# A change to a kernel

A Trainium2 kernel in raw Bass. Each change is traced through the code before it is run; then its result is given, and at the end why.

## The inputs

From the reference program:

~~~python
kernel_name = 'mk_prb_d1_jaxref_r8_68d156'
~~~

The reference program's inputs, by name, type and shape:

~~~text
L0_attn_x: float32 [8, 512, 128]
L0_attn_Wq: float32 [128, 128]
L0_attn_Wv: float32 [128, 128]
L0_attn_Wc: float32 [128, 128]
L0_attn_identity: float32 [128]
L0_attn_W_lh: float32 [128, 128]
L0_attn_W_rh: float32 [128, 128]
L0_ffn_theta: float32 [128, 128]
L0_ffn_phi: float32 [128, 128]
L0_ffn_theta_noise: float32 [128, 128]
L0_ffn_phi_noise: float32 [128, 128]
~~~

## The kernel

This version passes the check below.

~~~python
from contextlib import ExitStack
import math
import concourse.bass as bass
from concourse import mybir
ALU = mybir.AluOpType
ACT = mybir.ActivationFunctionType
F32 = mybir.dt.float32
I32 = mybir.dt.int32
BF16 = mybir.dt.bfloat16
AX = mybir.AxisListType
LN_EPS = 1e-5
RMS_EPS = 1e-6
NORM_EPS = 1e-8
POLAR_ITERS = 12
STEPS = 16
WARM = 4
TOL = 2e-5
FIRST = 4
GUESSES = WARM - 1
TWO_PI_A = 6.28125
TWO_PI_B = 0.0019350051879882812
TWO_PI_C = 2.0 * math.pi - TWO_PI_A - TWO_PI_B
ROUND = 12582912.0
SIN_MAX = 3.1415925
LN_ITER = 1
def bass_layer(nc, x, Wq, Wv, Wc, identity, W_lh, W_rh, theta, phi, theta_noise, phi_noise, out):
    B, T, C = x.shape
    P = C
    NCHUNK = T // STEPS
    GROUPS = B * NCHUNK // P
    GB = B // GROUPS
    TILES = GROUPS * STEPS
    GW = GROUPS * P
    BANK = 512
    BT = BANK // P
    BATCHES = TILES // BT
    XQ = 4
    QS = STEPS // XQ
    FFN_PASSES = 2
    FC = P // FFN_PASSES
    F0 = FIRST * GROUPS
    assert P == 128 and GROUPS == 2 and GB * NCHUNK == P and WARM == FFN_PASSES + 2 and F0 % BT == 0
    DVE_PROJ = [("u", t) for t in range(F0 + BT, TILES)] + [("u", t) for t in range(BT)]
    ACT_PROJ = [("u", t) for t in range(BT, F0)]
    V0 = TILES - F0 - len(ACT_PROJ)
    ACT_PROJ += [("v", t) for t in range(V0)]
    DVE_PROJ += [("v", t) for t in range(V0, TILES)]
    OUT_BATCHES = [(t, BT) for t in range(0, TILES - BT, BT)] + [(t, BT // 2) for t in range(TILES - BT, TILES, BT // 2)]
    BATCH_OF = [(b, t - first, n) for b, (first, n) in enumerate(OUT_BATCHES) for t in range(first, first + n)]
    ctx = ExitStack()
    with ctx:
        def sb(name, shape, dt=F32):
            return ctx.enter_context(nc.sbuf_tensor(name, shape, dt))
        def sem(name):
            return ctx.enter_context(nc.semaphore(name))
        bank = [ctx.enter_context(nc.psum_tensor(f"bank{i}", [P, BANK], F32)) for i in range(8)]
        X = sb("X", [P, GROUPS, STEPS, C])
        XN = sb("XN", [P, GROUPS, STEPS, C])
        XF = sb("XF", [P, GROUPS, STEPS, C])
        OUT = sb("OUT", [P, GROUPS, STEPS, C])
        XNT = sb("XNT", [P, STEPS * GW])
        UT = sb("UT", [P, STEPS * GW])
        VT = sb("VT", [P, STEPS * GW])
        WT = sb("WT", [P, STEPS * GW])
        RT = sb("RT", [P, STEPS * GW])
        EDGE = [sb(f"EDGE{g}", [P, GB, NCHUNK + 1]) for g in range(GROUPS)]
        EDGE_R = [sb(f"EDGE_R{g}", [P, GB, NCHUNK + 1]) for g in range(GROUPS)]
        EDGE_RI = [sb(f"EDGE_RI{g}", [P, GB, NCHUNK + 1]) for g in range(GROUPS)]
        START = [sb(f"START{g}", [P, P]) for g in range(GROUPS)]
        SQ = [sb(f"SQ{g}", [P, P]) for g in range(GROUPS)]
        MIX = [sb(f"MIX{g}", [P, P]) for g in range(GROUPS)]
        Q = [sb(f"Q{g}", [P, P]) for g in range(GROUPS)]
        SQ16 = [sb(f"SQ16_{g}", [P, P], BF16) for g in range(GROUPS)]
        Q16 = [sb(f"Q16_{g}", [P, P], BF16) for g in range(GROUPS)]
        MEAN16 = sb("MEAN16", [P, P], BF16)
        EPS_MEAN16 = sb("EPS_MEAN16", [P, P], BF16)
        ONES16 = sb("ONES16", [P, P], BF16)
        DIFF = [sb(f"DIFF{g}", [P, P]) for g in range(GROUPS)]
        STATS = sb("STATS", [P, TILES, 6])
        MV = sb("MV", [P, TILES, 2])
        SD = sb("SD", [P, TILES])
        RSTD = sb("RSTD", [P, TILES])
        SHIFT = sb("SHIFT", [P, TILES])
        WQ = sb("WQ", [P, P])
        WV = sb("WV", [P, P])
        WC = sb("WC", [P, P])
        WVT = sb("WVT", [P, P])
        WCT = sb("WCT", [P, P])
        MT = sb("MT", [P, P])
        WP = [sb(f"WP{m}", [P, P]) for m in range(2)]
        PX = [sb(f"PX{m}", [P, P]) for m in range(2)]
        PXT = [[sb(f"PXT{m}_{par}", [P, P]) for m in range(2)] for par in range(2)]
        PP = [sb(f"PP{m}", [P, P]) for m in range(2)]
        SSW = sb("SSW", [P, 2])
        NRM = sb("NRM", [P, 2])
        NRE = sb("NRE", [P, 2])
        NRI = sb("NRI", [P, 2])
        ROOT_OF_ONE = sb("ROOT_OF_ONE", [P, 2])
        H0 = sb("H0", [P, 1])
        IDENT = sb("IDENT", [P, P])
        IDENT15 = sb("IDENT15", [P, P])
        ONES_WIDE = sb("ONES_WIDE", [P, BANK])
        ONES = ONES_WIDE[:, 0:P]
        MEAN = sb("MEAN", [P, P])
        EPS_MEAN = sb("EPS_MEAN", [P, P])
        EPS_LN = sb("EPS_LN", [P, 1])
        ANG = sb("ANG", [P, 2, P])
        NOISE = sb("NOISE", [P, 2, P])
        TURN = sb("TURN", [P, 2, P])
        CS = sb("CS", [P, FFN_PASSES, 2, FC])
        RPACK = [sb(f"RPACK{i}", [P, P]) for i in range(2)]
        FSQ = sb("FSQ", [P, 2, 2 * FC])
        FS = sb("FS", [P, 2, FC])
        FR = sb("FR", [P, 2, FC])
        PV = sb("PV", [P, 2, P])
        RINV = sb("RINV", [P, TILES])
        SAMES = sb("SAMES", [1, P])
        SAME = sb("SAME", [1, 1])
        FLAG = sb("FLAG", [1, 2], I32)
        x_view = x.rearrange("(g b) (k j) c -> g (b k) j c", g=GROUPS, j=STEPS)
        out_view = out.rearrange("(g b) (k j) c -> g (b k) j c", g=GROUPS, j=STEPS)
        names = """wp_loaded w_loaded h0_loaded ang_loaded ones_ready consts_ready ident_ready id15_ready
            polar_ss polar_tot polar_nrm polar_inv polar_nre wp_transposed w_transposed wt_copied
            gram_done pp_done next_done px_copied
            stats_done mv_done sd_done rstd_done shift_done xn_dve xn_act xn_pool xt_done xt_copied mt_done mt_copied
            u_done u_copied v_done v_copied ang_sum turn_a turn_b turn_c turn_d cs_done
            ffn_done ffn_sq ffn_sum ffn_root xf_done h0_placed edge_init start_saved
            pv_done pack_init pack_done rt_done rinv_done y_done out_done
            same_done same_tot same_row flag_ready stored""".split()
        S = {n: sem(n) for n in names}
        x_loaded = [sem(f"x_loaded{q}") for q in range(XQ)]
        w_ready = [sem(f"w_ready{g}") for g in range(GROUPS)]
        y_ready = [sem(f"y_ready{g}") for g in range(GROUPS)]
        m_ready = [sem(f"m_ready{g}") for g in range(GROUPS)]
        sq_ready = [sem(f"sq_ready{g}") for g in range(GROUPS)]
        q_ready = [sem(f"q_ready{g}") for g in range(GROUPS)]
        s_ready = [sem(f"s_ready{g}") for g in range(GROUPS)]
        r_ready = [sem(f"r_ready{g}") for g in range(GROUPS)]
        ri_ready = [sem(f"ri_ready{g}") for g in range(GROUPS)]
        pxt_copied = [sem(f"pxt_copied{m}") for m in range(2)]
        same = [sem(f"same{g}") for g in range(GROUPS)]
        OT = PXT[POLAR_ITERS % 2]
        GRAM, NEXT, NEXTT, PRE = bank[0:2], bank[2:4], bank[4:6], bank[6:8]
        Y, SUM, SIDE, ROW_R = bank[0:2], bank[2:4], bank[4:6], bank[6:8]
        def cols(j, g):
            return slice(j * GW + g * P, j * GW + (g + 1) * P)
        def split(ap):
            return ap.rearrange("p (b k) -> p b k", b=GB)
        def edge_new(buf):
            return buf[:, :, 1:NCHUNK + 1]
        def edge_old(buf):
            return buf[:, :, 0:NCHUNK]
        def r_of(j, g):
            return edge_new(EDGE_R[g]) if j == STEPS - 1 else split(RT[:, cols(j, g)])
        def r_before(j, g):
            return r_of(j - 1, g) if j else edge_old(EDGE_R[g])
        def state(j, g):
            return edge_new(EDGE[g]) if j == STEPS - 1 else split(WT[:, cols(j, g)])
        def guess_start(j, g):
            return split(UT[:, cols(j, g)])
        LAGS = 7
        START_AT = (3, 6)
        OUT_AT = (WARM - 1) * TILES
        def done(p, j):
            return p * STEPS + j - FIRST
        def passes(eng, one_pass):
            for p in range(WARM):
                one_pass(p, F0 if p == 0 else 0, p * TILES, 0)
        def more_passes(eng, one_pass):
            eng.wait_ge(S["flag_ready"], 1)
            more = eng.value_load(FLAG[0:1, 0:1], min_val=0, max_val=1)
            with eng.If(more > 0):
                with eng.Fori(WARM, NCHUNK - 1 + GUESSES) as p:
                    one_pass(p, 0, None, 0)
                one_pass(NCHUNK - 1 + GUESSES, 0, OUT_AT, 1)
            eng.end_ifs()
        def slots(n0, at):
            for n in range(n0, TILES + (LAGS if at == OUT_AT else 0)):
                yield n, *divmod(n, GROUPS)
        def side_slot(at, n):
            return -1 if at is None else at + n
        def guess(at):
            return at is not None and at < OUT_AT
        def renewed(at):
            return at is None or at > TILES
        def ri_count(p):
            return p - 1
        def low(at):
            return at is not None and at < 2 * TILES
        def ffn_item(slot, again):
            k = slot - TILES
            return k if 0 <= k < FFN_PASSES * TILES and not again else None
        def out_item(slot, again):
            m = slot - OUT_AT
            return (m, again * TILES + m) if 0 <= m < TILES else (None, None)
        def batch(m, again):
            b, i, n = BATCH_OF[m]
            return again * len(OUT_BATCHES) + b, i, n
        def y_bank(b):
            return (SIDE[0], SIDE[1], ROW_R[1])[b % 3]
        def proj(kind):
            return (MT, UT) if kind == "u" else (WVT, VT)
        block = ctx.enter_context(nc.Block())
        @block.sync
        def _(sp):
            sp.dma_start(WP[0][:, :], W_lh).then_inc(S["wp_loaded"], 16)
            for q in range(XQ):
                for g in range(GROUPS):
                    sp.dma_start(X[:, g, q * QS:(q + 1) * QS, :],
                                 x_view[g, :, q * QS:(q + 1) * QS, :]).then_inc(x_loaded[q], 16)
                if q == 0:
                    for src, dst in ((Wv, WV), (Wc, WC), (Wq, WQ)):
                        sp.dma_start(dst[:, :], src).then_inc(S["w_loaded"], 16)
            def store(t):
                for j in range(QS, STEPS + 1, QS):
                    sp.wait_ge(S["out_done"], t * TILES + j * GROUPS)
                    for g in range(GROUPS):
                        sp.dma_start(out_view[g, :, j - QS:j, :],
                                     OUT[:, g, j - QS:j, :]).then_inc(S["stored"], 16)
                sp.wait_ge(S["stored"], 16 * (t + 1) * XQ * GROUPS)
            store(0)
            sp.wait_ge(S["flag_ready"], 1)
            more = sp.value_load(FLAG[0:1, 0:1], min_val=0, max_val=1)
            with sp.If(more > 0):
                store(1)
            sp.end_ifs()
        @block.gpsimd
        def _(pool):
            pool.memset(IDENT[:, :], 0.0).then_inc(S["ident_ready"], 1)
            pool.wait_ge(S["ident_ready"], 1)
            pool.affine_select(out=IDENT[:, :], in_=IDENT[:, :], compare_op=ALU.not_equal, fill=1.0, base=0,
                               pattern=[[-1, P]], channel_multiplier=1).then_inc(S["ident_ready"], 1)
            for src, dst in ((theta, ANG[:, 0, :]), (phi, ANG[:, 1, :]),
                             (theta_noise, NOISE[:, 0, :]), (phi_noise, NOISE[:, 1, :])):
                pool.dma_start(dst, src).then_inc(S["ang_loaded"], 16)
            pool.dma_start(H0[:, :], identity.rearrange("(c a) -> c a", a=1)).then_inc(S["h0_loaded"], 16)
            for b in range(BATCHES):
                t = b * BT + 3
                j, g = divmod(t, GROUPS)
                pool.wait_ge(S["rstd_done"], b + 1)
                pool.tensor_scalar(XN[:, g, j, :], X[:, g, j, :], MV[:, t, 0:1], RSTD[:, t:t + 1],
                                   ALU.subtract, ALU.mult).then_inc(S["xn_pool"], 1)
            def one_pass(p, n0, at, again):
                if at == OUT_AT:
                    pool.wait_ge(S["v_copied"], len(ACT_PROJ))
                    pool.wait_ge(S["u_copied"], len(DVE_PROJ) + 1)
                for n, j, g in slots(n0, at):
                    if n in START_AT and at == OUT_AT and not again:
                        e = START_AT.index(n)
                        pool.wait_ge(ri_ready[e], ri_count(p))
                        pool.tensor_tensor(split(START[e][:, :]), edge_new(EDGE[e]), edge_new(EDGE_RI[e]),
                                           ALU.mult).then_inc(S["start_saved"], 1)
                    k = ffn_item(side_slot(at, n) - 4, again)
                    if k is not None:
                        pool.wait_ge(S["ffn_root"], k + 1)
                        h, mj, mg = k // TILES, k % TILES // GROUPS, k % GROUPS
                        pool.tensor_tensor(XF[:, mg, mj, h * FC:(h + 1) * FC], X[:, mg, mj, h * FC:(h + 1) * FC],
                                           FR[:, k % 2, :], ALU.add).then_inc(S["xf_done"], 1)
                    m, k = out_item(side_slot(at, n), again)
                    if m is not None:
                        pool.wait_ge(w_ready[g], done(p, j) + 1)
                        if k >= 2:
                            pool.wait_ge(S["y_done"], k - 1)
                        pool.tensor_tensor(split(PV[:, n % 2, :]), split(VT[:, cols(j, g)]), state(j, g),
                                           ALU.mult).then_inc(S["pv_done"], 1)
                    if n < TILES:
                        pool.wait_ge(r_ready[g], done(p, j) + 1)
                        r = r_of(j, g) if j < STEPS - 1 or at == OUT_AT else edge_old(EDGE_R[g])
                        pool.tensor_tensor(split((Q16 if guess(at) else Q)[g][:, :]), r, r,
                                           ALU.mult).then_inc(q_ready[g], 1)
            passes(pool, one_pass)
            more_passes(pool, one_pass)
        @block.scalar
        def _(act):
            act.dma_start(WP[1][:, :], W_rh).then_inc(S["wp_loaded"], 16)
            act.wait_ge(S["ones_ready"], 1)
            act.activation(ROOT_OF_ONE[:, 0:1], ONES_WIDE[:, 0:1], ACT.Sqrt)
            act.wait_ge(S["polar_tot"], 1)
            act.activation(NRM[:, :], PRE[0][:, 0:2], ACT.Sqrt).then_inc(S["polar_nrm"], 1)
            for it in range(POLAR_ITERS):
                if it < POLAR_ITERS - 1:
                    for m in range(2):
                        act.wait_ge(S["next_done"], it * 4 + m + 1)
                        act.copy(PX[m][:, :], NEXT[m][:, 0:P]).then_inc(S["px_copied"], 1)
                    act.wait_ge(S["next_done"], it * 4 + 4)
                    act.copy(PXT[(it + 1) % 2][1][:, :], NEXTT[1][:, 0:P]).then_inc(pxt_copied[1], 1)
                b = it - LN_ITER - 1
                if 0 <= b < BATCHES:
                    act.wait_ge(S["mv_done"], (b + 1) * BT)
                    act.activation(SD[:, b * BT:(b + 1) * BT], MV[:, b * BT:(b + 1) * BT, 1:2], ACT.Sqrt,
                                   bias=EPS_LN[:, :]).then_inc(S["sd_done"], 1)
                b = it - LN_ITER - 2
                if 0 <= b < BATCHES:
                    act.wait_ge(S["shift_done"], b + 1)
                    for t in range(b * BT + 1, b * BT + 3):
                        j, g = divmod(t, GROUPS)
                        act.activation(XN[:, g, j, :], X[:, g, j, :], ACT.Identity, bias=SHIFT[:, t:t + 1],
                                       scale=RSTD[:, t:t + 1]).then_inc(S["xn_act"], 1)
                b = it - LN_ITER - 3
                if 0 <= b < BATCHES:
                    act.wait_ge(S["xt_done"], b + 1)
                    act.copy(XNT[:, b * BANK:(b + 1) * BANK], PRE[b % 2][:, :]).then_inc(S["xt_copied"], 1)
                if it == POLAR_ITERS - 2:
                    act.wait_ge(S["turn_d"], 1)
                    for a in range(2):
                        act.activation(CS[:, :, a, :], ANG[:, a, :].rearrange("p (h c) -> p h c", h=FFN_PASSES),
                                       ACT.Sin).then_inc(S["cs_done"], 1)
            act.activation(ROOT_OF_ONE[:, 1:2], ONES_WIDE[:, 0:1], ACT.Sqrt)
            def side_work(p, slot, again):
                k = slot - 1 - F0
                if 0 <= k < len(ACT_PROJ):
                    kind, t = ACT_PROJ[k]
                    act.wait_ge(S["v_done"], k + 1)
                    act.copy(proj(kind)[1][:, t * P:(t + 1) * P], SIDE[k % 2][:, 0:P]).then_inc(S["v_copied"], 1)
                k = ffn_item(slot - 1, again)
                if k is not None:
                    act.wait_ge(S["ffn_done"], k + 1)
                    if k >= 2:
                        act.wait_ge(S["ffn_sum"], k - 1)
                    act.activation(FSQ[:, k % 2, :], SIDE[k % 2][:, 0:2 * FC], ACT.Square).then_inc(S["ffn_sq"], 1)
                k = ffn_item(slot - 3, again)
                if k is not None:
                    act.wait_ge(S["ffn_sum"], k + 1)
                    if k >= 2:
                        act.wait_ge(S["xf_done"], k - 1)
                    act.activation(FR[:, k % 2, :], FS[:, k % 2, :], ACT.Sqrt).then_inc(S["ffn_root"], 1)
                m, k = out_item(slot - 1, again)
                if m is not None:
                    b, i, _ = batch(m, again)
                    mj, mg = divmod(m, GROUPS)
                    act.wait_ge(r_ready[mg], done(p, mj) + 1)
                    if i == 0 and b >= 2:
                        act.wait_ge(S["rt_done"], b - 1)
                    act.copy(split(RPACK[b % 2][32 * i:32 * i + 1, :]),
                             r_of(mj, mg)[32 * i:32 * i + 1, :, :]).then_inc(S["pack_done"], 1)
            def one_pass(p, n0, at, again):
                for n, j, g in slots(n0, at):
                    if n < TILES:
                        act.wait_ge(w_ready[g], done(p, j) + 1)
                        act.activation(split((SQ16 if low(at) else SQ)[g][:, :]),
                                       guess_start(j, g) if at == 0 and j == FIRST else state(j, g),
                                       ACT.Square).then_inc(sq_ready[g], 1)
                    side_work(p, side_slot(at, n), again)
                    if n < TILES:
                        act.wait_ge(s_ready[g], done(p, j) + 1)
                        act.activation(r_of(j, g), split(SUM[g][:, 0:P]), ACT.Sqrt).then_inc(r_ready[g], 1)
            passes(act, one_pass)
            more_passes(act, one_pass)
        @block.vector
        def _(dve):
            dve.memset(ONES_WIDE[:, :], 1.0).then_inc(S["ones_ready"], 1)
            dve.memset(MEAN[:, :], 1.0 / C).then_inc(S["consts_ready"], 1)
            dve.memset(EPS_MEAN[:, :], RMS_EPS / C).then_inc(S["consts_ready"], 1)
            dve.memset(EPS_LN[:, :], LN_EPS).then_inc(S["consts_ready"], 1)
            dve.memset(MEAN16[:, :], 1.0 / C).then_inc(S["consts_ready"], 1)
            dve.memset(EPS_MEAN16[:, :], RMS_EPS / C).then_inc(S["consts_ready"], 1)
            dve.memset(ONES16[:, :], 1.0).then_inc(S["consts_ready"], 1)
            for g in range(GROUPS):
                dve.memset(EDGE[g][:, :, :], 0.0).then_inc(S["edge_init"], 1)
                dve.memset(EDGE_R[g][:, :, :], 1.0).then_inc(S["edge_init"], 1)
                dve.memset(EDGE_RI[g][:, :, :], 1.0).then_inc(S["edge_init"], 1)
                dve.memset(RPACK[g][:, :], 0.0).then_inc(S["pack_init"], 1)
            dve.wait_ge(S["ident_ready"], 2)
            dve.tensor_scalar(IDENT15[:, :], IDENT[:, :], 1.5, None, ALU.mult).then_inc(S["id15_ready"], 1)
            dve.wait_ge(S["wp_loaded"], 2 * 16)
            for m in range(2):
                dve.tensor_tensor_reduce(out=PP[m][:, :], in0=WP[m][:, :], in1=WP[m][:, :], scale=1.0, scalar=0.0,
                                         op0=ALU.mult, op1=ALU.add,
                                         accum_out=SSW[:, m:m + 1]).then_inc(S["polar_ss"], 1)
            dve.wait_ge(S["polar_nrm"], 1)
            dve.tensor_scalar(NRE[:, :], NRM[:, :], NORM_EPS, None, ALU.add).then_inc(S["polar_nre"], 1)
            dve.wait_ge(S["polar_nre"], 1)
            dve.reciprocal(NRI[:, :], NRE[:, :]).then_inc(S["polar_inv"], 1)
            dve.wait_ge(S["polar_inv"], 1)
            dve.wait_ge(S["wp_transposed"], 1)
            for m in range(2):
                dve.tensor_scalar(PX[m][:, :], WP[m][:, :], NRI[:, m:m + 1], None,
                                  ALU.mult).then_inc(S["px_copied"], 1)
            for m in range(2):
                dve.tensor_scalar(PXT[0][m][:, :], PRE[1][:, m * P:(m + 1) * P], NRI[:, m:m + 1], None,
                                  ALU.mult).then_inc(pxt_copied[m], 1)
            def angles_sum():
                dve.wait_ge(S["ang_loaded"], 4 * 16)
                dve.tensor_tensor(ANG[:, :, :], ANG[:, :, :], NOISE[:, :, :], ALU.add).then_inc(S["ang_sum"], 1)
            def angles_shifted():
                dve.wait_ge(S["ang_sum"], 1)
                dve.tensor_scalar(ANG[:, 0, :], ANG[:, 0, :], math.pi / 2, None, ALU.add).then_inc(S["ang_sum"], 1)
            def turns():
                dve.wait_ge(S["ang_sum"], 2)
                dve.tensor_scalar(TURN[:, :, :], ANG[:, :, :], 0.5 / math.pi, ROUND, ALU.mult,
                                  ALU.add).then_inc(S["turn_a"], 1)
            def turns_rounded():
                dve.wait_ge(S["turn_a"], 1)
                dve.tensor_scalar(TURN[:, :, :], TURN[:, :, :], ROUND, None, ALU.subtract).then_inc(S["turn_b"], 1)
            def turns_off(n, part):
                dve.wait_ge(S["turn_b"], 1)
                if n:
                    dve.wait_ge(S["turn_c"], n)
                dve.scalar_tensor_tensor(out=ANG[:, :, :], in0=TURN[:, :, :], scalar=-part, in1=ANG[:, :, :],
                                         op0=ALU.mult, op1=ALU.add).then_inc(S["turn_c"], 1)
            def angles_clipped():
                dve.wait_ge(S["turn_c"], 3)
                dve.tensor_scalar(ANG[:, :, :], ANG[:, :, :], SIN_MAX, -SIN_MAX, ALU.min,
                                  ALU.max).then_inc(S["turn_d"], 1)
            def place_h0():
                dve.wait_ge(S["h0_loaded"], 16)
                dve.wait_ge(S["edge_init"], 3 * GROUPS)
                for g in range(GROUPS):
                    dve.tensor_scalar(EDGE[g][:, :, 0:1], EDGE[g][:, :, 0:1], H0[:, 0:1], None,
                                      ALU.add).then_inc(S["h0_placed"], 1)
            def weights_transposed():
                dve.wait_ge(S["w_transposed"], 1)
                dve.tensor_copy(WVT[:, :], PRE[1][:, 2 * P:3 * P]).then_inc(S["wt_copied"], 1)
                dve.tensor_copy(WCT[:, :], PRE[1][:, 3 * P:4 * P]).then_inc(S["wt_copied"], 1)
            def row_stats(b, tiles):
                if 0 <= b < BATCHES:
                    dve.wait_ge(x_loaded[b * BT // GROUPS // QS], 16 * GROUPS)
                    for t in range(b * BT, (b + 1) * BT)[tiles]:
                        j, g = divmod(t, GROUPS)
                        dve.bn_stats(STATS[:, t, :], X[:, g, j, :]).then_inc(S["stats_done"], 1)
            def row_mean_var(b):
                if 0 <= b < BATCHES:
                    for t in range(b * BT, (b + 1) * BT):
                        dve.wait_ge(S["stats_done"], t + 1)
                        dve.bn_aggr(MV[:, t, :], STATS[:, t, :]).then_inc(S["mv_done"], 1)
            def row_rstd(b):
                if 0 <= b < BATCHES:
                    dve.wait_ge(S["sd_done"], b + 1)
                    dve.reciprocal(RSTD[:, b * BT:(b + 1) * BT],
                                   SD[:, b * BT:(b + 1) * BT]).then_inc(S["rstd_done"], 1)
            def rows_normalised(b):
                if 0 <= b < BATCHES:
                    dve.wait_ge(S["rstd_done"], b + 1)
                    t = b * BT + 1
                    dve.scalar_tensor_tensor(out=SHIFT[:, t:t + 2], in0=MV[:, t:t + 2, 0], scalar=-1.0,
                                             in1=RSTD[:, t:t + 2], op0=ALU.mult,
                                             op1=ALU.mult).then_inc(S["shift_done"], 1)
                    t = b * BT
                    j, g = divmod(t, GROUPS)
                    dve.tensor_scalar(XN[:, g, j, :], X[:, g, j, :], MV[:, t, 0:1], RSTD[:, t:t + 1],
                                      ALU.subtract, ALU.mult).then_inc(S["xn_dve"], 1)
            dve.wait_ge(S["id15_ready"], 1)
            for it in range(POLAR_ITERS):
                for m in range(2):
                    dve.wait_ge(S["gram_done"], it * 2 + m + 1)
                    dve.scalar_tensor_tensor(out=PP[m][:, :], in0=GRAM[m][:, 0:P], scalar=-0.5,
                                             in1=IDENT15[:, :], op0=ALU.mult, op1=ALU.add).then_inc(S["pp_done"], 1)
                if it == 1:
                    weights_transposed()
                if it == 2:
                    angles_shifted()
                if it == POLAR_ITERS - 3:
                    turns_rounded()
                if it == POLAR_ITERS - 2:
                    turns_off(2, TWO_PI_C)
                row_rstd(it - LN_ITER - 2)
                row_mean_var(it - LN_ITER - 1)
                rows_normalised(it - LN_ITER - 2)
                row_stats(it - LN_ITER, slice(0, 1))
                for m in range(2):
                    last = it == POLAR_ITERS - 1
                    if m == 0 or last:
                        dve.wait_ge(S["next_done"], it * 4 + (m + 1 if last else m + 3))
                        dve.tensor_copy(PXT[(it + 1) % 2][m][:, :],
                                        NEXTT[m][:, 0:P]).then_inc(pxt_copied[m], 1)
                if it == 1:
                    angles_sum()
                if it == 2:
                    turns()
                row_stats(it - LN_ITER, slice(1, BT))
                if it == POLAR_ITERS - 3:
                    turns_off(0, TWO_PI_A)
                    turns_off(1, TWO_PI_B)
                if it == POLAR_ITERS - 2:
                    angles_clipped()
                    place_h0()
            dve.wait_ge(S["mt_done"], 1)
            dve.tensor_copy(MT[:, :], GRAM[0][:, 0:P]).then_inc(S["mt_copied"], 1)
            dve.wait_ge(S["u_done"], 1)
            for g in range(GROUPS):
                dve.tensor_copy(UT[:, cols(FIRST, g)], ROW_R[0][:, g * P:(g + 1) * P]).then_inc(w_ready[g], 1)
            dve.tensor_copy(UT[:, (F0 + GROUPS) * P:(F0 + BT) * P],
                            ROW_R[0][:, GROUPS * P:BT * P]).then_inc(S["u_copied"], 1)
            def edge_inverse(p, g):
                dve.wait_ge(r_ready[g], done(p, 0))
                dve.reciprocal(edge_new(EDGE_RI[g]), edge_new(EDGE_R[g])).then_inc(ri_ready[g], 1)
            def check_stage(p, g, stage):
                if stage == 0:
                    dve.wait_ge(r_ready[g], done(p, STEPS))
                    dve.wait_ge(S["start_saved"], g + 1)
                    dve.tensor_tensor(split(DIFF[g][:, :]), split(START[g][:, :]), edge_new(EDGE_R[g]),
                                      ALU.mult).then_inc(same[g], 1)
                if stage == 1:
                    dve.wait_ge(same[g], 1)
                    dve.wait_ge(w_ready[g], done(p, STEPS))
                    dve.tensor_tensor(split(DIFF[g][:, :]), edge_new(EDGE[g]), split(DIFF[g][:, :]),
                                      ALU.subtract).then_inc(same[g], 1)
                if stage == 2:
                    dve.wait_ge(same[g], 2)
                    dve.tensor_tensor(DIFF[g][:, :], DIFF[g][:, :], DIFF[g][:, :], ALU.mult).then_inc(same[g], 1)
                if stage == 3:
                    dve.wait_ge(same[g], 3)
                    dve.wait_ge(q_ready[g], done(p, STEPS))
                    dve.scalar_tensor_tensor(out=DIFF[g][:, :], in0=Q[g][:, :], scalar=TOL * TOL, in1=DIFF[g][:, :],
                                             op0=ALU.mult, op1=ALU.is_gt).then_inc(S["same_done"], 1)
            def side_work(slot, again):
                k = slot - 2 - F0
                if 0 <= k < len(DVE_PROJ):
                    kind, t = DVE_PROJ[k]
                    dve.wait_ge(S["u_done"], k + 2)
                    dve.tensor_copy(proj(kind)[1][:, t * P:(t + 1) * P],
                                    ROW_R[(k + 1) % 2][:, 0:P]).then_inc(S["u_copied"], 1)
                k = ffn_item(slot - 3, again)
                if k is not None:
                    dve.wait_ge(S["ffn_sq"], k + 1)
                    if k >= 2:
                        dve.wait_ge(S["ffn_root"], k - 1)
                    dve.tensor_tensor(FS[:, k % 2, :], FSQ[:, k % 2, 0:FC], FSQ[:, k % 2, FC:2 * FC],
                                      ALU.add).then_inc(S["ffn_sum"], 1)
                m = slot - 5 - OUT_AT
                if 0 <= m < TILES + LAGS and slot >= OUT_AT:
                    for b, (first, size) in enumerate(OUT_BATCHES):
                        count = again * len(OUT_BATCHES) + b
                        t = m - size + 1
                        if first <= t < first + size:
                            tj, tg = divmod(t, GROUPS)
                            if t == first:
                                dve.wait_ge(S["rinv_done"], count + 1)
                                dve.wait_ge(S["y_done"], again * TILES + first + size)
                            dve.scalar_tensor_tensor(out=OUT[:, tg, tj, :],
                                                     in0=y_bank(count)[:, (t - first) * P:(t - first + 1) * P],
                                                     scalar=RINV[:, t:t + 1], in1=XF[:, tg, tj, :],
                                                     op0=ALU.mult, op1=ALU.add).then_inc(S["out_done"], 1)
                m, _ = out_item(slot - 4, again)
                if m is not None:
                    count, i, size = batch(m, again)
                    if i == size - 1:
                        dve.wait_ge(S["rt_done"], count + 1)
                        dve.reciprocal(RINV[:, m + 1 - size:m + 1], ROW_R[0][:, 0:size]).then_inc(S["rinv_done"], 1)
            def u_ready(p, m):
                for pipe, copied, before in ((DVE_PROJ, "u_copied", 1), (ACT_PROJ, "v_copied", 0)):
                    if ("u", m) in pipe:
                        if (m >= F0) == (p == 0):
                            dve.wait_ge(S[copied], pipe.index(("u", m)) + 1 + before)
                        return
                dve.wait_ge(S["u_copied"], 1)
            def one_pass(p, n0, at, again):
                for n, j, g in slots(n0, at):
                    if at == OUT_AT and not again:
                        if n - TILES in (1, 2):
                            check_stage(p, 0, n - TILES - 1)
                    i = done(p, j)
                    if at in (0, TILES) and n < TILES:
                        u_ready(p, n)
                    if n >= TILES or (at == 0 and j == FIRST):
                        side_work(side_slot(at, n), again)
                    elif j == 0 and renewed(at):
                        edge_inverse(p, g)
                        dve.wait_ge(ri_ready[g], ri_count(p))
                        dve.wait_ge(y_ready[g], i)
                        dve.tensor_tensor(split(MIX[g][:, :]), split(Y[g][:, 0:P]), edge_old(EDGE_RI[g]),
                                          ALU.mult).then_inc(m_ready[g], 1)
                        side_work(side_slot(at, n), again)
                        dve.wait_ge(m_ready[g], i)
                        dve.tensor_tensor(WT[:, cols(j, g)], MIX[g][:, :], UT[:, cols(j, g)],
                                          ALU.add).then_inc(w_ready[g], 1)
                    else:
                        dve.wait_ge(r_ready[g], i)
                        dve.tensor_tensor(split(MIX[g][:, :]), split(UT[:, cols(j, g)]), r_before(j, g),
                                          ALU.mult).then_inc(m_ready[g], 1)
                        side_work(side_slot(at, n), again)
                        dve.wait_ge(y_ready[g], i)
                        dve.wait_ge(m_ready[g], i)
                        if j == STEPS - 1 and at == OUT_AT and not again:
                            dve.wait_ge(S["start_saved"], GROUPS)
                        dve.tensor_tensor(state(j, g), split(MIX[g][:, :]), split(Y[g][:, 0:P]),
                                          ALU.add).then_inc(w_ready[g], 1)
            passes(dve, one_pass)
            for e, stage in ((1, 0), (0, 2), (1, 1), (0, 3), (1, 2), (1, 3)):
                check_stage(WARM - 1, e, stage)
            dve.wait_ge(S["same_tot"], 1)
            dve.tensor_scalar(SAMES[:, :], SUM[1][0:1, 0:P], GROUPS * P - 0.5, None, ALU.is_ge, ALU.add,
                              accum_out=SAME[:, :]).then_inc(S["same_row"], 1)
            dve.wait_ge(S["same_row"], 1)
            dve.tensor_scalar(FLAG[:, 0:1], SAME[:, :], P - 0.5, None, ALU.is_lt).then_inc(S["flag_ready"], 1)
            dve.wait_ge(S["stored"], 16 * XQ * GROUPS)
            more_passes(dve, one_pass)
        @block.tensor
        def _(pe):
            def keep_warm(n):
                for _ in range(n):
                    pe.matmul(bank[0][:, 0:P], ONES[:, :], ONES[:, :], start=True, stop=True)
            pe.wait_ge(S["ones_ready"], 1)
            keep_warm(6)
            pe.wait_ge(S["polar_ss"], 2)
            pe.matmul(PRE[0][:, 0:2], ONES[:, :], SSW[:, :], start=True, stop=True).then_inc(S["polar_tot"], 1)
            pe.wait_ge(S["ident_ready"], 2)
            for m in range(2):
                last = pe.transpose(PRE[1][:, m * P:(m + 1) * P], WP[m][:, :], IDENT[:, :])
            last.then_inc(S["wp_transposed"], 1)
            keep_warm(2)
            def transpose_tiles(b, half):
                if not 0 <= b < BATCHES:
                    return
                if b < 2:
                    pe.wait_ge(S["polar_nrm"], 1)
                    pe.wait_ge(S["wt_copied"], 2)
                else:
                    pe.wait_ge(S["xt_copied"], b - 1)
                for k in range(half * BT // 2, (half + 1) * BT // 2):
                    j, g = divmod(b * BT + k, GROUPS)
                    pe.wait_ge(*((S["xn_dve"], b + 1), (S["xn_act"], 2 * b + 1),
                                 (S["xn_act"], 2 * b + 2), (S["xn_pool"], b + 1))[k])
                    last = pe.transpose(PRE[b % 2][:, k * P:(k + 1) * P], XN[:, g, j, :], IDENT[:, :])
                if half:
                    last.then_inc(S["xt_done"], 1)
            for it in range(POLAR_ITERS):
                for m in range(2):
                    pe.wait_ge(S["px_copied"], it * 2 + m + 1)
                    pe.matmul(GRAM[m][:, 0:P], PX[m][:, :], PX[m][:, :], start=True,
                              stop=True).then_inc(S["gram_done"], 1)
                if it == 1:
                    pe.wait_ge(S["w_loaded"], 3 * 16)
                    for i, w in enumerate((WV, WC)):
                        last = pe.transpose(PRE[1][:, (2 + i) * P:(3 + i) * P], w[:, :], IDENT[:, :])
                    last.then_inc(S["w_transposed"], 1)
                transpose_tiles(it - LN_ITER - 3, 0)
                for m in range(2):
                    pe.wait_ge(pxt_copied[m], it + 1)
                    pe.wait_ge(S["pp_done"], it * 2 + m + 1)
                    if it < POLAR_ITERS - 1:
                        pe.matmul(NEXT[m][:, 0:P], PXT[it % 2][m][:, :], PP[m][:, :], start=True,
                                  stop=True).then_inc(S["next_done"], 1)
                for m in range(2):
                    pe.matmul(NEXTT[m][:, 0:P], PP[m][:, :], PXT[it % 2][m][:, :], start=True,
                              stop=True).then_inc(S["next_done"], 1)
                transpose_tiles(it - LN_ITER - 3, 1)
            for m in range(2):
                pe.wait_ge(pxt_copied[m], POLAR_ITERS + 1)
            pe.matmul(GRAM[0][:, 0:P], WQ[:, :], OT[1][:, :], start=True, stop=True).then_inc(S["mt_done"], 1)
            for b in range(POLAR_ITERS - LN_ITER - 3, BATCHES):
                transpose_tiles(b, 0)
                transpose_tiles(b, 1)
            pe.wait_ge(S["mt_copied"], 1)
            pe.wait_ge(S["xt_copied"], BATCHES)
            pe.matmul(ROW_R[0][:, :], MT[:, :], XNT[:, F0 * P:F0 * P + BANK], start=True, stop=True).then_inc(S["u_done"], 1)
            pe.wait_ge(S["cs_done"], 2)
            pe.wait_ge(S["h0_placed"], GROUPS)
            def side_work(p, slot, again):
                k = slot - F0
                if 0 <= k < len(ACT_PROJ):
                    kind, t = ACT_PROJ[k]
                    if k >= 2:
                        pe.wait_ge(S["v_copied"], k - 1)
                    pe.matmul(SIDE[k % 2][:, 0:P], proj(kind)[0][:, :], XNT[:, t * P:(t + 1) * P],
                              start=True, stop=True).then_inc(S["v_done"], 1)
                if 0 <= k < len(DVE_PROJ):
                    kind, t = DVE_PROJ[k]
                    if k >= 1:
                        pe.wait_ge(S["u_copied"], k)
                    pe.matmul(ROW_R[(k + 1) % 2][:, 0:P], proj(kind)[0][:, :], XNT[:, t * P:(t + 1) * P],
                              start=True, stop=True).then_inc(S["u_done"], 1)
                k = ffn_item(slot, again)
                if k is not None:
                    h, m = divmod(k, TILES)
                    if k == 0:
                        pe.wait_ge(S["v_copied"], len(ACT_PROJ))
                    if k >= 2:
                        pe.wait_ge(S["ffn_sq"], k - 1)
                    pe.matmul(SIDE[k % 2][:, 0:2 * FC].rearrange("r (a c) -> r a c", a=2),
                              XNT[:, m * P:(m + 1) * P], CS[:, h, :, :],
                              start=True, stop=True).then_inc(S["ffn_done"], 1)
                m, k = out_item(slot - 1, again)
                if m is not None:
                    b, i, _ = batch(m, again)
                    if k == 0:
                        pe.wait_ge(S["ffn_sq"], FFN_PASSES * TILES)
                        pe.wait_ge(S["u_copied"], len(DVE_PROJ) + 1)
                    if i == 0 and b >= 3:
                        first, size = OUT_BATCHES[(b - 3) % len(OUT_BATCHES)]
                        pe.wait_ge(S["out_done"], (b - 3) // len(OUT_BATCHES) * TILES + first + size)
                    pe.wait_ge(S["pv_done"], k + 1)
                    pe.matmul(y_bank(b)[:, i * P:(i + 1) * P], PV[:, m % 2, :], WCT[:, :],
                              start=True, stop=True).then_inc(S["y_done"], 1)
                m, k = out_item(slot - 2, again)
                if m is not None:
                    b, i, size = batch(m, again)
                    if i == size - 1:
                        pe.wait_ge(S["pack_init"], 2)
                        pe.wait_ge(S["pack_done"], k + 1)
                        if b:
                            pe.wait_ge(S["rinv_done"], b)
                        pe.matmul(ROW_R[0][:, 0:size], RPACK[b % 2][:, :], IDENT[:, 0:32 * size:32],
                                  start=True, stop=True).then_inc(S["rt_done"], 1)
            def one_pass(p, n0, at, again):
                for n, j, g in slots(n0, at):
                    if n < TILES:
                        pe.wait_ge(w_ready[g], done(p, j) + 1)
                        start = at == 0 and j == FIRST
                        w = guess_start(j, g) if start else edge_old(EDGE[g]) if j == STEPS - 1 else state(j, g)
                        pe.matmul(split(Y[g][:, 0:P]), OT[0][:, :], w, start=True,
                                  stop=True).then_inc(y_ready[g], 1)
                        ones = start or (j == 0 and renewed(at))
                        if not start:
                            pe.wait_ge(q_ready[g], done(p, j))
                        if guess(at):
                            q, eps_mean = ONES16[:, :] if ones else Q16[g][:, :], EPS_MEAN16
                        else:
                            q, eps_mean = ONES if ones else Q[g][:, :], EPS_MEAN
                        sq, mean = (SQ16[g], MEAN16) if low(at) else (SQ[g], MEAN)
                        pe.matmul(SUM[g][:, 0:P], eps_mean[:, :], q, start=True, stop=False)
                        pe.wait_ge(sq_ready[g], done(p, j) + 1)
                        pe.matmul(SUM[g][:, 0:P], mean[:, :], sq[:, :], start=False,
                                  stop=True).then_inc(s_ready[g], 1)
                    side_work(p, side_slot(at, n), again)
            passes(pe, one_pass)
            pe.wait_ge(S["same_done"], GROUPS)
            pe.matmul(SUM[1][:, 0:P], ONES[:, :], DIFF[0][:, :], start=True, stop=False)
            pe.matmul(SUM[1][:, 0:P], ONES[:, :], DIFF[1][:, :], start=False, stop=True).then_inc(S["same_tot"], 1)
            more_passes(pe, one_pass)
_INS = ['L0_attn_x', 'L0_attn_Wq', 'L0_attn_Wv', 'L0_attn_Wc', 'L0_attn_identity', 'L0_attn_W_lh', 'L0_attn_W_rh',
        'L0_ffn_theta', 'L0_ffn_phi', 'L0_ffn_theta_noise', 'L0_ffn_phi_noise']
_OUTS = [((8, 512, 128), 'float32')]
def kernel(**inputs):
    import numpy as _np
    import concourse.bacc as _bacc
    from concourse import mybir as _mybir
    from concourse.bass_utils import run_bass_kernel_spmd as _run
    nc = _bacc.Bacc("TRN2", target_bir_lowering=False, num_devices=1)
    arrays, args = {}, []
    for name in _INS:
        a = _np.ascontiguousarray(inputs[name])
        arrays[f"in_{name}_dram"] = a
        args.append(nc.dram_tensor(f"in_{name}_dram", a.shape, _mybir.dt.from_np(a.dtype), kind="ExternalInput").ap())
    for i, (shape, dtype) in enumerate(_OUTS):
        dt = _mybir.dt.from_np(_np.dtype(dtype))
        args.append(nc.dram_tensor(f"out_{i}_dram", shape, dt, kind="ExternalOutput").ap())
    bass_layer(nc, *args)
    r = _run(nc, [arrays], core_ids=[0])
    return r.results[0]["out_0_dram"]
~~~

## The check

Each version is built for the chip and then run in the instruction-level simulator with its race detector on. The run must end, and the outputs must be finite and agree with the reference within bounds. A version can fail by a data race, a semaphore race, a deadlock, NaN or inf, wrong values, a read of memory that it has not written, or a refusal by the build. The simulator fills memory that was never written with NaN and refuses most reads of bytes that still belong to an earlier tile. The race detector takes semaphore waits and drains, with what follows from them, as order. Queue order serves between TensorE's matmuls and transposes, except in the row-tile case below; on another engine it does not order a compute instruction's write after an earlier compute instruction's read, whatever the distance. It also counts as data races, when nothing orders them, two engines on one PSUM bank and 32-partition quadrant, reads included; two matmuls from different row tiles of one tiling mode into one bank and quadrant; and two Pool instructions in which different Q7 cores both read or both write the same 16 partitions, the cores being counted from each operand's start partition. A wait on an engine's compute instruction covers its earlier compute instructions. Most reads of SBUF or PSUM bytes last written under another tensor's name are refused, padding included.

## Change 1, to the kernel above

~~~diff
--- before.py
+++ after.py
@@ -35,6 +35,7 @@
     BT = BANK // P
     BATCHES = TILES // BT
     XQ = 4
+    STORES = ((0, 4), (4, 8), (8, 12), (12, 14), (14, 16))
     QS = STEPS // XQ
     FFN_PASSES = 2
     FC = P // FFN_PASSES
@@ -76,6 +77,7 @@
         EPS_MEAN16 = sb("EPS_MEAN16", [P, P], BF16)
         ONES16 = sb("ONES16", [P, P], BF16)
         DIFF = [sb(f"DIFF{g}", [P, P]) for g in range(GROUPS)]
+        STAYED = [sb(f"STAYED{g}", [P, P], BF16) for g in range(GROUPS)]
         STATS = sb("STATS", [P, TILES, 6])
         MV = sb("MV", [P, TILES, 2])
         SD = sb("SD", [P, TILES])
@@ -122,7 +124,7 @@
         names = """wp_loaded w_loaded h0_loaded ang_loaded ones_ready consts_ready ident_ready id15_ready
             polar_ss polar_tot polar_nrm polar_inv polar_nre wp_transposed w_transposed wt_copied
             gram_done pp_done next_done px_copied
-            stats_done mv_done sd_done rstd_done shift_done xn_dve xn_act xn_pool xt_done xt_copied mt_done mt_copied
+            stats_done mv_done sd_done rstd_done shift_done xn_dve xn_act xn_pool xt_done xt_copied xt_last_copied mt_done mt_copied
             u_done u_copied v_done v_copied ang_sum turn_a turn_b turn_c turn_d cs_done
             ffn_done ffn_sq ffn_sum ffn_root xf_done h0_placed edge_init start_saved
             pv_done pack_init pack_done rt_done rinv_done y_done out_done
@@ -212,12 +214,12 @@
                     for src, dst in ((Wv, WV), (Wc, WC), (Wq, WQ)):
                         sp.dma_start(dst[:, :], src).then_inc(S["w_loaded"], 16)
             def store(t):
-                for j in range(QS, STEPS + 1, QS):
-                    sp.wait_ge(S["out_done"], t * TILES + j * GROUPS)
+                for first, last in STORES:
+                    sp.wait_ge(S["out_done"], t * TILES + last * GROUPS)
                     for g in range(GROUPS):
-                        sp.dma_start(out_view[g, :, j - QS:j, :],
-                                     OUT[:, g, j - QS:j, :]).then_inc(S["stored"], 16)
-                sp.wait_ge(S["stored"], 16 * (t + 1) * XQ * GROUPS)
+                        sp.dma_start(out_view[g, :, first:last, :],
+                                     OUT[:, g, first:last, :]).then_inc(S["stored"], 16)
+                sp.wait_ge(S["stored"], 16 * (t + 1) * len(STORES) * GROUPS)
             store(0)
             sp.wait_ge(S["flag_ready"], 1)
             more = sp.value_load(FLAG[0:1, 0:1], min_val=0, max_val=1)
@@ -297,14 +299,13 @@
                         act.activation(XN[:, g, j, :], X[:, g, j, :], ACT.Identity, bias=SHIFT[:, t:t + 1],
                                        scale=RSTD[:, t:t + 1]).then_inc(S["xn_act"], 1)
                 b = it - LN_ITER - 3
-                if 0 <= b < BATCHES:
+                if 0 <= b < BATCHES - 1:
                     act.wait_ge(S["xt_done"], b + 1)
                     act.copy(XNT[:, b * BANK:(b + 1) * BANK], PRE[b % 2][:, :]).then_inc(S["xt_copied"], 1)
                 if it == POLAR_ITERS - 2:
                     act.wait_ge(S["turn_d"], 1)
-                    for a in range(2):
-                        act.activation(CS[:, :, a, :], ANG[:, a, :].rearrange("p (h c) -> p h c", h=FFN_PASSES),
-                                       ACT.Sin).then_inc(S["cs_done"], 1)
+                    act.activation(CS[:, :, :, :], ANG[:, :, :].rearrange("p a (h c) -> p h a c", h=FFN_PASSES),
+                                   ACT.Sin).then_inc(S["cs_done"], 1)
             act.activation(ROOT_OF_ONE[:, 1:2], ONES_WIDE[:, 0:1], ACT.Sqrt)
             def side_work(p, slot, again):
                 k = slot - 1 - F0
@@ -476,6 +477,8 @@
                     place_h0()
             dve.wait_ge(S["mt_done"], 1)
             dve.tensor_copy(MT[:, :], GRAM[0][:, 0:P]).then_inc(S["mt_copied"], 1)
+            dve.wait_ge(S["xt_done"], BATCHES)
+            dve.tensor_copy(XNT[:, (BATCHES - 1) * BANK:], PRE[(BATCHES - 1) % 2][:, :]).then_inc(S["xt_last_copied"], 1)
             dve.wait_ge(S["u_done"], 1)
             for g in range(GROUPS):
                 dve.tensor_copy(UT[:, cols(FIRST, g)], ROW_R[0][:, g * P:(g + 1) * P]).then_inc(w_ready[g], 1)
@@ -501,7 +504,7 @@
                 if stage == 3:
                     dve.wait_ge(same[g], 3)
                     dve.wait_ge(q_ready[g], done(p, STEPS))
-                    dve.scalar_tensor_tensor(out=DIFF[g][:, :], in0=Q[g][:, :], scalar=TOL * TOL, in1=DIFF[g][:, :],
+                    dve.scalar_tensor_tensor(out=STAYED[g][:, :], in0=Q[g][:, :], scalar=TOL * TOL, in1=DIFF[g][:, :],
                                              op0=ALU.mult, op1=ALU.is_gt).then_inc(S["same_done"], 1)
             def side_work(slot, again):
                 k = slot - 2 - F0
@@ -583,13 +586,13 @@
                               accum_out=SAME[:, :]).then_inc(S["same_row"], 1)
             dve.wait_ge(S["same_row"], 1)
             dve.tensor_scalar(FLAG[:, 0:1], SAME[:, :], P - 0.5, None, ALU.is_lt).then_inc(S["flag_ready"], 1)
-            dve.wait_ge(S["stored"], 16 * XQ * GROUPS)
+            dve.wait_ge(S["stored"], 16 * len(STORES) * GROUPS)
             more_passes(dve, one_pass)
         @block.tensor
         def _(pe):
             def keep_warm(n):
                 for _ in range(n):
-                    pe.matmul(bank[0][:, 0:P], ONES[:, :], ONES[:, :], start=True, stop=True)
+                    pe.matmul(bank[1][:, 0:P], ONES[:, :], ONES[:, :], start=True, stop=True)
             pe.wait_ge(S["ones_ready"], 1)
             keep_warm(6)
             pe.wait_ge(S["polar_ss"], 2)
@@ -641,10 +644,12 @@
             for b in range(POLAR_ITERS - LN_ITER - 3, BATCHES):
                 transpose_tiles(b, 0)
                 transpose_tiles(b, 1)
+            keep_warm(5)
             pe.wait_ge(S["mt_copied"], 1)
-            pe.wait_ge(S["xt_copied"], BATCHES)
+            pe.wait_ge(S["xt_copied"], BATCHES - 1)
             pe.matmul(ROW_R[0][:, :], MT[:, :], XNT[:, F0 * P:F0 * P + BANK], start=True, stop=True).then_inc(S["u_done"], 1)
-            pe.wait_ge(S["cs_done"], 2)
+            pe.wait_ge(S["cs_done"], 1)
+            pe.wait_ge(S["xt_last_copied"], 1)
             pe.wait_ge(S["h0_placed"], GROUPS)
             def side_work(p, slot, again):
                 k = slot - F0
@@ -715,8 +720,8 @@
                     side_work(p, side_slot(at, n), again)
             passes(pe, one_pass)
             pe.wait_ge(S["same_done"], GROUPS)
-            pe.matmul(SUM[1][:, 0:P], ONES[:, :], DIFF[0][:, :], start=True, stop=False)
-            pe.matmul(SUM[1][:, 0:P], ONES[:, :], DIFF[1][:, :], start=False, stop=True).then_inc(S["same_tot"], 1)
+            pe.matmul(SUM[1][:, 0:P], ONES16[:, :], STAYED[0][:, :], start=True, stop=False)
+            pe.matmul(SUM[1][:, 0:P], ONES16[:, :], STAYED[1][:, :], start=False, stop=True).then_inc(S["same_tot"], 1)
             more_passes(pe, one_pass)
 _INS = ['L0_attn_x', 'L0_attn_Wq', 'L0_attn_Wv', 'L0_attn_Wc', 'L0_attn_identity', 'L0_attn_W_lh', 'L0_attn_W_rh',
         'L0_ffn_theta', 'L0_ffn_phi', 'L0_ffn_theta_noise', 'L0_ffn_phi_noise']
~~~

### Trace

1. The hunks in order.
   - `STORES` is added: five column ranges of `OUT`.
   - `STAYED{g}`: two new bf16 [128,128] SBUF tensors.
   - Semaphore `xt_last_copied` is added.
   - `store` loops over `STORES`; the `stored` totals change, in SP and in the vector block.
   - The scalar copy of `PRE[b % 2]` into `XNT` stops at batch `BATCHES - 2`.
   - Two Sin activations become one over all of `CS`, so `cs_done` ends at 1.
   - The vector engine copies the last `XNT` batch and increments `xt_last_copied`.
   - Stage 3 of the check writes `STAYED` instead of `DIFF`.
   - `keep_warm` moves from bank 0 to bank 1, and a third call is added.
   - Tensor waits become `xt_copied` 7, `cs_done` 1 and `xt_last_copied` 1.
   - The final count uses `ONES16` and `STAYED`.

2. Constants: B=8, T=512, C=128. NCHUNK=32, GROUPS=2, GB=4, TILES=32, BT=4, BATCHES=8, F0=8, GW=256.

3. Stores. `STORES` covers steps 0-4, 4-8, 8-12, 12-14 and 14-16, each step once. The waits on `out_done` are 8, 16, 24, 28, 32. Is `out_done` incremented in tile order? `OUT_BATCHES` runs 0,4,...,24 with size 4, then (28,2) and (30,2). Tile t is emitted at m = t+size-1: tile 27 at m=30, tile 28 at m=29, tile 29 at m=30, tile 30 at m=31. That puts tile 28 (m=29) ahead of tile 27, so the order is not plain ascending.

4. Does that break a wait? At m=29 the inner loop goes over batches in order: batch (24,4) gives t=26; batch (28,2) gives t=28, inside 28..29. So the sequence is: m=27: t=24; m=28: t=25 (for size 2, t=27, below 28, no); m=29: t=26, then 28; m=30: t=27, then 29; m=31: batch (28,2) t=30 is out of range, batch (30,2) t=30; m=32: t=31. The count after tile 27 is 27+1 (tile 28 already counted), that is 28. So `out_done` 24 means tiles 0-23, as before; 28 is reached at tile 27, with tiles 0-28 all written; 32 means all. The range 12-14 needs tiles 24-27, and count 28 contains them, since the 27 increments before it are tiles 0-26 and 28 and the 28th is tile 27. It closes, with no slack at that one place.

5. Is `t == first` still served for tile 28 at m=29? That code is unchanged, and its waits on `rinv_done` and `y_done` are unchanged.

6. `stored`: 10 DMAs of 16 make 160 per store. SP waits 16*(t+1)*5*2 = 160, then 320. The vector block waits 16*5*2 = 160. Could a later DMA's increment satisfy the 160? Store 1's DMAs need `out_done` 40, which the vector engine reaches only after its own wait, so every increment up to 160 is from store 0. The Trainium skill's DMA page warns that a shared semaphore's intermediate values say nothing, but only the complete total is awaited here. DRAM ranges within a store are disjoint, and store 1 is issued after 160.

7. `XNT` split. The scalar loop has b = it-4, so it=11 gave b=7; the guard `b < BATCHES - 1` now skips it. `xt_copied` ends at 7. Who else waits for it? `transpose_tiles` waits b-1, at most 6 for b=7. The wait of `BATCHES` became 7. No wait for 8 remains.

8. The new copy reads `PRE[7 % 2]`, bank 7, into `XNT[:, 3584:4096]`, 512 columns from 512 columns, fp32. `dve.wait_ge(S["xt_done"], BATCHES)` orders it after the transposes of batch 7. Are those issued without needing the vector engine to progress? They stand at it=11 (the trailing `range(8, 8)` is empty), before the `WQ` matmul that increments `mt_done`, so nothing circular exists. Then `dve.wait_ge(S["u_done"], 1)` needs `mt_copied` and `xt_copied` 7, both given earlier than that point or by the scalar engine. No cycle.

9. Bank conflicts around bank 7. The tensor engine's next write to bank 6 or 7 is the u matmul into `ROW_R[0]`, bank 6; batch 6 there was read by the scalar copy covered by `xt_copied` 7. The first write to bank 7 is `DVE_PROJ` k=0 into `ROW_R[(0+1) % 2]`, in `side_work`, after `pe.wait_ge(S["xt_last_copied"], 1)`. The scalar read of bank 7 for batch 5 preceded the batch 7 transposes by `xt_copied` 6. Ordered.

10. Readers of `XNT` columns. The u matmul takes `XNT[:, 1024:1536]`, batch 2, covered by `xt_copied`. All later readers are in `side_work`, after both waits. The vector and scalar writes lie on disjoint columns.

11. Did the dropped eighth scalar copy carry another order? At it=11 the scalar engine does nothing else: px copies stop at it=10, and b=it-2 and b=it-3 exceed 7. The scalar reads of banks 2, 3 (`NEXT`) and 5 were already covered by `px_copied` and `pxt_copied` waits on the tensor engine. The Sin is covered by `cs_done`.

12. Merged Sin. Output `CS` is [128, 2, 2, 64] in order h, a, c; input "p a (h c) -> p h a c" gives [128, 2, 2, 64] with element steps 64, 128, 1. Element (h,a,c) reads `ANG[a, 64h+c]`, the same mapping as the two old calls. Partitions are in dim 0, with three free dims within the 4-D tensor layout that the Trainium skill's SBUF page describes. `act.wait_ge(S["turn_d"], 1)` covers the whole clipped `ANG`. `cs_done` reaches 1, the awaited value, and one instruction now covers both angles.

13. `keep_warm` in bank 1. The first two calls precede any `GRAM` matmul, and no other engine touches bank 1 then. The new `keep_warm(5)` comes after it=11: the vector read of `GRAM[1]` there increments `pp_done` to 24, and the tensor engine waits `pp_done` 24 before the last `NEXTT` matmul. Does it damage the pending `MT` read? That result is in `GRAM[0]`, bank 0, while the warm matmuls write bank 1. Bank 1 is next `Y[1]`, overwritten with `start=True` by the same queue before any `y_ready[1]`.

14. `STAYED`. is_gt yields 0 or 1, exact in bf16; inputs `Q` and `DIFF` are in SBUF fp32. Both writes are behind `same_done` 2, awaited before the count. `ONES16` is memset by the vector engine long before; the tensor engine's waits on vector instructions such as `pp_done` cover it. Both operands are bf16 and accumulate in fp32 PSUM bank 3; sums go up to 256, exactly compared with 255.5. Every byte of `STAYED` is written under its own name, and `DIFF` is no longer read by the tensor engine. The space growth is 512 bytes per partition.

15. Weighing. No fault was met. The riskiest new access is the vector copy of bank 7 into the last `XNT` columns, closed by `pe.wait_ge(S["xt_last_copied"], 1)` and, on its read side, by the `xt_done` wait of 8. Second is the 28-count store, closed by the emission order in step 4. The version is expected to pass.

Verdict before the run: it passes the check (chance of passing: 93 in 100).

### Result

The version failed with a data race.

~~~text
RaceCondition: Single-core race (core 0)
READ(OUT) without proper synchronization with prior op WRITE(OUT) which is DVE instruction #547, but this READ is only synchronized with DVE instructions through #546. The current op is SDMA packets on HWDGE queue of SP (qSPDynamicHW) engines 0,1,2,3,4,5,6,7,8,9,10,11,12,13,14,15 (#19 on engine 0).
Prior Instruction I-3632 : DVE TensorScalarPtr out=[dt.float32@OUT_set+3712:[[4096, 128], [1, 128]]] in=[dt.float32@bank4_set+384:[[512, 128], [1, 128]], dt.float32@RINV_set+27:[[32, 128], [1, 1]], dt.float32@XF_set+3712:[[4096, 128], [1, 128]]] op0=AluOpType.mult reverse0=False op1=AluOpType.add reverse1=False apply_transpose=False is_tensor_scalar_addr=False is_scalar_tensor_tensor=True is_tensor_tensor_scan=False negate_second_output=False  update:S[out_done]++1
Current Instruction I-75 :  SP DMACopy out=[dt.float32@out_0_dram_set+263680:[[2048, 128], [1, 256]]] in=[dt.float32@OUT_set+3584:[[4096, 128], [1, 256]]] queue=qSPDynamicHW mode=Copy oob_is_err=True cce_op=AluOpType.bypass single_packet=False ant_dge_precooked=True  update:S[stored]+=16
~~~

## Trying a fix

The message sets vector instruction #547, which writes `OUT` at offset 3712, against the SP store that reads from offset 3584. With strides of 2048 for g and 128 for j, the write is g=1, j=13, tile 27 (`RINV` +27), and the read is steps 12-14 of g=1. `t = m - size + 1` emits tile 26 then 28 at m=29, and 27 then 29 at m=30. Tiles 0-26 make 27 increments, tile 28 makes the 28th, tile 27 the 29th. Step 4 counted one too few. The new range (12, 14) waits `last * GROUPS` = 28, which leaves out tile 27. The repair tried here waits for 29. The counts 8, 16, 24 and 32 cover their ranges. Giving each range its own count mends both rounds and leaves the vector order alone.

~~~diff
--- before.py
+++ after.py
@@ -36,5 +36,5 @@
     BATCHES = TILES // BT
     XQ = 4
-    STORES = ((0, 4), (4, 8), (8, 12), (12, 14), (14, 16))
+    STORES = ((0, 4, 8), (4, 8, 16), (8, 12, 24), (12, 14, 29), (14, 16, 32))
     QS = STEPS // XQ
     FFN_PASSES = 2
@@ -215,6 +215,6 @@
                         sp.dma_start(dst[:, :], src).then_inc(S["w_loaded"], 16)
             def store(t):
-                for first, last in STORES:
-                    sp.wait_ge(S["out_done"], t * TILES + last * GROUPS)
+                for first, last, count in STORES:
+                    sp.wait_ge(S["out_done"], t * TILES + count)
                     for g in range(GROUPS):
                         sp.dma_start(out_view[g, :, first:last, :],
~~~

At 29, tiles 0-28 are written, so the fourth store of either round follows tiles 24-27. The vector engine reaches 29 without help from SP, so no cycle arises. `len(STORES)` is still 5 and the `stored` totals of 160 and 320 hold. The main remaining risk is a fault further on, in the `STAYED` count or the second round, that the first error hid; the orders read there look closed. Chance of passing: 94 in 100.

The patched version passed the check.

The run confirms that waiting for 29 orders tile 27 before the store, and that no later fault was hidden on the paths it executed; the patched version was not run on a chip. The patch cures the fault and keeps all five ranges. "The vector engine reaches 29 without help from SP" is false as written: in the first round the vector engine needs the loads that SP issues before its stores, and before the second round it also waits for `stored` 160. Store 0 alone supplies that, so no cycle follows.

## Why change 1 failed

A wait for at least a count, on a semaphore that only one engine's compute instructions increment, covers the increments that come first in that engine's own order, whatever tile numbers they carry. That follows from the vector code's emission order and the check's rule that semaphore waits give order.

Before the change, SP waited at 8, 16, 24 and 32. Tiles 0 to 23 are emitted in order, and 32 means all, so the swapped tiles never lay at a boundary.

A chip could be harmed too: by the Trainium skill's overview, engines synchronise only through semaphores, so the DMA may fetch tile 27's old bytes. Whether timing would expose it is not run.

The trace in hindsight. Step 4 went wrong. It went to the right place and listed the right sequence, then said "the 27 increments before it are tiles 0-26 and 28 and the 28th is tile 27". It also claimed "tiles 0-28 all written" at count 28, which would be 29 tiles from 28 increments; that contradiction was visible on the page. The addition 27+1 counted what precedes tile 27 and was taken to include tile 27 itself.

Numbering the last increments against the emission list and setting them beside `last * GROUPS` would have shown the race, and also the count of 29 that the patched version waits for. Step 15 rested on this and ranked the store only second.

To carry over. When a change adds a wait at a new intermediate count or reorders the producer's increments, number the increments in the order its loop emits them and check that every tile read lies at or below the awaited number or is ordered by another wait; batches of unequal size can emit out of tile order.
